# A change to a kernel

A Trainium2 kernel in Tile for eight cores. Each change is traced through the code before it is run; then its result is given, and at the end why.

## The inputs

From the reference program:

~~~python
kernel_name = 'mk_decoder_postln_d1_seqx_r8_faa8b7'
~~~

The reference program's inputs, by name, type and shape, before any split over the cores:

~~~text
x: bfloat16 [8, 256, 128]
ctx_1024: bfloat16 [8, 256, 128]
L0_attn_ln_w: bfloat16 [128]
L0_attn_ln_b: bfloat16 [128]
L0_attn_W_in: bfloat16 [128, 580]
L0_attn_dt_bias: bfloat16 [4]
L0_attn_A_log: bfloat16 [4]
L0_attn_D: bfloat16 [4]
L0_attn_rms_w: bfloat16 [256]
L0_attn_W_out: bfloat16 [256, 128]
L0_xattn_Wq: bfloat16 [128, 128]
L0_xattn_bq: bfloat16 [128]
L0_xattn_Wk: bfloat16 [128, 128]
L0_xattn_bk: bfloat16 [128]
L0_xattn_Wv: bfloat16 [128, 128]
L0_xattn_bv: bfloat16 [128]
L0_xattn_Wo: bfloat16 [128, 128]
L0_xattn_bo: bfloat16 [128]
L0_ffn_gate_kernel: bfloat16 [128, 8]
L0_ffn_w0: bfloat16 [8, 128, 512]
L0_ffn_w1: bfloat16 [8, 128, 512]
L0_ffn_wo: bfloat16 [8, 512, 128]
~~~

## The kernel

This version passes the check below. Lines that stand in the diff are not repeated here, as marked.

~~~python
import numpy as np
import ml_dtypes
from concourse import bass, mybir
F32 = mybir.dt.float32
BF16 = mybir.dt.bfloat16
AF = mybir.ActivationFunctionType
ALU = mybir.AluOpType
PSUM = bass.MemoryType.PSUM
def input_shard_spec():
    return {
# ... lines 11 to 17 stand in the diff
    c[:, C_ID:C_ID + 128] = np.eye(128)
    c[:, C_SL:C_SL + 128] = i[:, None] > i[None, :]
    c[:, C_U:C_U + 128] = i[:, None] <= i[None, :]
    t = np.arange(256, dtype=np.float32)
    inv = (1.0 / 10000.0 ** (np.arange(0, 16, 2, dtype=np.float32) / 16.0)).astype(np.float32)
    ang = t[None, :] * inv[:, None]
    cos = np.ones((32, 256), np.float32)
    sin = np.zeros((32, 256), np.float32)
    cos[0:16:2] = np.cos(ang)
    cos[1:16:2] = np.cos(ang)
    sin[0:16:2] = -np.sin(ang)
    sin[1:16:2] = np.sin(ang)
    c[:, C_TB:C_TB + 256] = 0.5 * np.concatenate([cos, sin, cos, sin], 0)
# ... lines 31 to 36 stand in the diff
    V, S, G, T, SP = nc.vector, nc.scalar, nc.gpsimd, nc.tensor, nc.sync
    out = outs[0]
    ctab = nc.inline_tensor(_consts(), name="ktab")
    with tc.sbuf_pool(name="sb", bufs=1) as sb:
        def st(shape, dt, name):
# ... lines 42 to 90 stand in the diff
            SP.dma_start(out=w1[:, e2, :], in_=ins["L0_ffn_w1"][e2].rearrange("e d f -> d e f"))
            SP.dma_start(out=wo[:, e2], in_=ins["L0_ffn_wo"][e2].rearrange("e (p c) d -> p e c d", p=128))
# ... lines 93 to 123 stand in the diff
            for t in range(2):
                V.tensor_scalar(out=xn[:, t, :], in0=x_sb[:, t, :], scalar1=mv1[:, t, 0:1], scalar2=rs1[:, t:t + 1],
# ... lines 126 to 135 stand in the diff
            for t in range(2):
# ... lines 137 to 147 stand in the diff
            for t in range(2):
                T.matmul(xp[:, t, :], lhsT=hT[:, t * 128:(t + 1) * 128], rhs=WX[:, 256:512], start=True, stop=True)
            zp = ps([128, 2, 256], F32, "zp")
# ... lines 151 to 170 stand in the diff
            PBC = st([128, 2, 256], BF16, "PBC")
            V.scalar_tensor_tensor(out=PBC[:], in0=tb[:], scalar=1.0, in1=bcp[:], op0=ALU.add, op1=ALU.mult)
            V.tensor_tensor(out=PBC[:], in0=PBC[:], in1=cst[:, C_TB:C_TB + 512].rearrange("p (a b) -> p a b", a=2), op=ALU.mult)
            gp = ps([128, 3, 128], F32, "gp")
            T.matmul(gp[:, 0, :], lhsT=PBC[:, 0, 0:128], rhs=PBC[:, 1, 0:128], start=True, stop=True)
            T.matmul(gp[:, 1, :], lhsT=PBC[:, 0, 128:256], rhs=PBC[:, 1, 128:256], start=True, stop=True)
# ... lines 177 to 200 stand in the diff
            S.activation(out=tz[:], in_=zp[:], func=AF.Tanh, scale=0.5)
            sz = st([128, 2, 256], BF16, "sz")
# ... lines 203 to 217 stand in the diff
                    dst = yp[64 * (h % 2):64 * (h % 2) + 64, h // 2, :]
                    hs = slice(h * 64, h * 64 + 64)
                    T.matmul(dst, lhsT=Px[:, lt, hs], rhs=idD[:, h, :], start=True, stop=False)
                    if lt == 0:
                        T.matmul(dst, lhsT=Xc[:, 0, hs], rhs=M[:, 0, h, :], start=False, stop=True)
                    else:
                        T.matmul(dst, lhsT=Xc[:, 1, hs], rhs=M[:, 1, h, :], start=False, stop=False)
                        T.matmul(dst, lhsT=Xc[:, 0, hs], rhs=M[:, 2, h, :], start=False, stop=True)
                V.tensor_tensor(out=yz[:, lt], in0=sz[:, :, lt * 128:(lt + 1) * 128], in1=yp[:], op=ALU.mult)
                V.tensor_tensor(out=sq[:, lt], in0=yz[:, lt], in1=yz[:, lt], op=ALU.mult)
                op_ = ps([128, 132], F32, f"op{lt}")
                for c in range(2):
# ... lines 230 to 388 stand in the diff
~~~

## The check

Each version is built for the chip and then run in the instruction-level simulator with its race detector on. The run must end, and the outputs must be finite and agree with the reference within bounds. A version can fail by a data race, a semaphore race, a deadlock, NaN or inf, wrong values, a read of memory that it has not written, or a refusal by the build. The simulator fills memory that was never written with NaN and refuses most reads of bytes that still belong to an earlier tile. Tile gives a tile its slot at its first write; tiles of one tag take their slots in the order in which the code first writes them, while other ready work may be reordered; a deadlock over slots is found when the kernel is built.

## Change 1, to the kernel above

~~~diff
--- before.py
+++ after.py
@@ -11,7 +11,7 @@
         "x": (("core_a", "core_b", "hbm"), None, None),
         "ctx_1024": (("core_a", "core_b", "hbm"), None, None),
     }
-C_ID, C_SL, C_U, C_TB, C_TC, C_HM, C_END = 0, 128, 256, 384, 640, 896, 900
+C_ID, C_SL, C_U, C_TB, C_TC, C_HM, C_HB, C_END = 0, 128, 256, 384, 640, 896, 900, 916
 def _consts():
     c = np.zeros((128, C_END), np.float32)
     i = np.arange(128)
@@ -31,6 +31,7 @@
     c[:, C_TC:C_TC + 256] = 0.5 * np.concatenate([cos, cos, sin, sin], 0)
     for j in range(4):
         c[:, C_HM + j] = ((i // 8) % 4) == j
+    c[:, C_HB:C_HB + 16] = (i[:, None] // 8) == np.arange(16)[None, :]
     return c.astype(ml_dtypes.bfloat16)
 def kernel(tc, ins, outs):
     nc = tc.nc
@@ -42,49 +43,48 @@
             return sb.tile(shape, dt, name=name)
         x_sb = st([128, 2, 128], BF16, "x_sb")
         cst = st([128, C_END], BF16, "cst")
-        WX = st([128, 644], BF16, "WX")
+        WX = st([128, 580], BF16, "WX")
         lnw = st([128, 1], BF16, "lnw")
         lnb = st([128, 1], BF16, "lnb")
         dtb = st([1, 4], BF16, "dtb")
         alog = st([128, 4], BF16, "alog")
         dsk = st([128, 4], BF16, "dsk")
         ctx = st([128, 2, 128], BF16, "ctx")
-        wkr = st([128, 128], BF16, "wkr")
-        wqr = st([128, 128], BF16, "wqr")
-        wvr = st([128, 128], BF16, "wvr")
-        wor = st([128, 128], BF16, "wor")
+        wr = st([128, 4, 128], BF16, "wr")
         bq = st([128, 1], BF16, "bq")
         bk = st([128, 1], BF16, "bk")
         bv = st([1, 128], BF16, "bv")
         bo = st([1, 128], BF16, "bo")
+        boc = st([128, 1], BF16, "boc")
         rmsw = st([128, 2], BF16, "rmsw")
         wout = st([128, 2, 128], BF16, "wout")
         gate = st([128, 8], BF16, "gate")
         w0 = st([128, 8, 512], BF16, "w0")
         w1 = st([128, 8, 512], BF16, "w1")
         wo = st([128, 8, 4, 128], BF16, "wo")
-        def col(v, n=128):
+        def col(v):
             return v[:].rearrange("(p a) -> p a", a=1)
+        def row(v):
+            return v[:].rearrange("(a p) -> a p", a=1)
         SP.dma_start(out=x_sb[:], in_=ins["x"][0].rearrange("(t p) d -> p t d", p=128))
-        S.dma_start(out=cst[:], in_=ctab[:, :])
-        SP.dma_start(out=WX[:, 0:580], in_=ins["L0_attn_W_in"][:, :])
-        G.dma_start(out=lnw[:], in_=col(ins["L0_attn_ln_w"]))
-        G.dma_start(out=lnb[:], in_=col(ins["L0_attn_ln_b"]))
+        S.dma_start(out=WX[:], in_=ins["L0_attn_W_in"][:, :])
+        SP.dma_start(out=cst[:], in_=ctab[:, :])
         S.dma_start(out=alog[:], in_=ins["L0_attn_A_log"][:].partition_broadcast(128))
-        G.dma_start(out=dtb[:], in_=ins["L0_attn_dt_bias"][:].rearrange("(a p) -> a p", a=1))
-        G.dma_start(out=dsk[:], in_=ins["L0_attn_D"][:].partition_broadcast(128))
+        SP.dma_start(out=lnw[:], in_=col(ins["L0_attn_ln_w"]))
+        S.dma_start(out=lnb[:], in_=col(ins["L0_attn_ln_b"]))
+        SP.dma_start(out=dtb[:], in_=row(ins["L0_attn_dt_bias"]))
+        SP.dma_start(out=dsk[:], in_=ins["L0_attn_D"][:].partition_broadcast(128))
         SP.dma_start(out=ctx[:], in_=ins["ctx_1024"][0].rearrange("(t p) d -> p t d", p=128))
-        SP.dma_start(out=wkr[:], in_=ins["L0_xattn_Wk"][:, :])
-        SP.dma_start(out=wvr[:], in_=ins["L0_xattn_Wv"][:, :])
-        SP.dma_start(out=wqr[:], in_=ins["L0_xattn_Wq"][:, :])
+        for i, nm in enumerate(("Wk", "Wv", "Wq", "Wo")):
+            SP.dma_start(out=wr[:, i, :], in_=ins["L0_xattn_" + nm][:, :])
         SP.dma_start(out=wout[:], in_=ins["L0_attn_W_out"][:, :].rearrange("(c p) d -> p c d", p=128))
-        G.dma_start(out=rmsw[:], in_=ins["L0_attn_rms_w"][:].rearrange("(c p) -> p c", p=128))
-        G.dma_start(out=bk[:], in_=col(ins["L0_xattn_bk"]))
-        G.dma_start(out=bq[:], in_=col(ins["L0_xattn_bq"]))
-        G.dma_start(out=bv[:], in_=ins["L0_xattn_bv"][:].rearrange("(a p) -> a p", a=1))
-        G.dma_start(out=bo[:], in_=ins["L0_xattn_bo"][:].rearrange("(a p) -> a p", a=1))
-        SP.dma_start(out=wor[:], in_=ins["L0_xattn_Wo"][:, :])
+        SP.dma_start(out=rmsw[:], in_=ins["L0_attn_rms_w"][:].rearrange("(c p) -> p c", p=128))
+        SP.dma_start(out=bk[:], in_=col(ins["L0_xattn_bk"]))
+        SP.dma_start(out=bv[:], in_=row(ins["L0_xattn_bv"]))
+        SP.dma_start(out=bq[:], in_=col(ins["L0_xattn_bq"]))
         SP.dma_start(out=gate[:], in_=ins["L0_ffn_gate_kernel"][:, :])
+        SP.dma_start(out=bo[:], in_=row(ins["L0_xattn_bo"]))
+        SP.dma_start(out=boc[:], in_=col(ins["L0_xattn_bo"]))
         for q in range(4):
             e2 = slice(2 * q, 2 * q + 2)
             SP.dma_start(out=w0[:, e2, :], in_=ins["L0_ffn_w0"][e2].rearrange("e d f -> d e f"))
@@ -93,31 +93,59 @@
         ident = cst[:, C_ID:C_ID + 128]
         SLm = cst[:, C_SL:C_SL + 128]
         Um = cst[:, C_U:C_U + 128]
-        TBt = cst[:, C_TB:C_TB + 256]
-        TCt = cst[:, C_TC:C_TC + 256]
-        ones = st([128, 128], BF16, "ones")
-        V.memset(ones[:], 1.0)
         nhalf = st([128, 2], F32, "nhalf")
         V.memset(nhalf[:], -0.5)
         ebase = st([128, 4], F32, "ebase")
         V.memset(ebase[:], float(np.float32(np.e)))
+        ones = st([128, 128], BF16, "ones")
+        V.memset(ones[:], 1.0)
+        mean1 = st([128, 128], BF16, "mean1")
+        V.memset(mean1[:], 1.0 / 128)
+        warm = st([128, 1], F32, "warm")
+        S.activation(out=warm[:], in_=nhalf[:, 0:1], func=AF.Softplus)
+        Vx = st([128, 2, 4, 4, 32], BF16, "Vx")
+        Ox = st([128, 4, 32], BF16, "Ox")
+        G.memset(Vx[:], 0.0)
+        G.memset(Ox[:], 0.0)
+        for j in range(4):
+            G.memset(Ox[:, j, 8 * j:8 * j + 8], 1.0)
         def rsqrt2(dst, src):
             G.tensor_tensor(out=dst, in0=src, in1=nhalf[:, 0:dst.shape[1]], op=ALU.pow)
-        def ln_stats(src_of_t, eps, nm):
-            bst = st([128, 2, 6], F32, nm + "_st")
-            mv = st([128, 2, 2], F32, nm + "_mv")
-            ve = st([128, 2], F32, nm + "_ve")
-            rs = st([128, 2], F32, nm + "_rs")
-            for t in range(2):
-                V.bn_stats(out=bst[:, t, :], in_=src_of_t(t))
-                V.bn_aggr(out=mv[:, t, :], in_=bst[:, t, :])
-            V.tensor_scalar(out=ve[:], in0=mv[:, :, 1], scalar1=eps, scalar2=None, op0=ALU.add)
-            rsqrt2(rs[:], ve[:])
+        def rsqrt_eps(dst, src, eps):
+            V.tensor_scalar(out=dst, in0=src, scalar1=eps, scalar2=None, op0=ALU.add)
+            rsqrt2(dst, dst)
+        def ln1(src, eps, nm):
+            bst = st([128, 6], F32, nm + "_st")
+            mv = st([128, 2], F32, nm + "_mv")
+            rs = st([128, 1], F32, nm + "_rs")
+            V.bn_stats(out=bst[:], in_=src)
+            V.bn_aggr(out=mv[:], in_=bst[:])
+            rsqrt_eps(rs[:], mv[:, 1:2], eps)
             return mv, rs
+        def norm(dst, src, mv, rs):
+            V.tensor_scalar(out=dst, in0=src, scalar1=mv[:, 0:1], scalar2=rs[:], op0=ALU.subtract, op1=ALU.mult)
         with tc.psum_pool(name="pa", bufs=8) as pa:
             def ps(shape, dt=F32, name="p"):
                 return pa.tile(shape, dt, tag="p", name=name)
-            mv1, rs1 = ln_stats(lambda t: x_sb[:, t, :], 1e-6, "l1")
+            bst = st([128, 2, 6], F32, "l1_st")
+            mv1 = st([128, 2, 2], F32, "l1_mv")
+            rs1 = st([128, 2], F32, "l1_rs")
+            for t in range(2):
+                V.bn_stats(out=bst[:, t, :], in_=x_sb[:, t, :])
+                V.bn_aggr(out=mv1[:, t, :], in_=bst[:, t, :])
+            rsqrt_eps(rs1[:], mv1[:, :, 1], 1e-6)
+            b_lhs = st([128, 2, 128], BF16, "b_lhs")
+            for i in range(2):
+                wsl = WX[:, 512 + 32 * i:544 + 32 * i]
+                pr = wsl.rearrange("p (a b) -> p a b", b=2)
+                if i == 0:
+                    dst = b_lhs[:, 0, :].rearrange("p (r s k) -> p s r k", r=2, s=2)
+                else:
+                    dst = b_lhs[:, 1, :].rearrange("p (s r k) -> p s r k", r=2, s=2)
+                V.tensor_copy(out=dst[:, 0], in_=wsl.unsqueeze(1).to_broadcast([128, 2, 32]))
+                dsw = dst[:, 1].rearrange("p r (a b) -> p r a b", b=2)
+                for b in range(2):
+                    V.tensor_copy(out=dsw[:, :, :, b], in_=pr[:, :, 1 - b].unsqueeze(1).to_broadcast([128, 2, 16]))
             xn = st([128, 2, 128], BF16, "xn")
             hT = st([128, 256], BF16, "hT")
             hTp = ps([128, 256], BF16, "hTp")
@@ -126,10 +154,6 @@
                                 op0=ALU.subtract, op1=ALU.mult)
                 T.transpose(hTp[:, t * 128:(t + 1) * 128], xn[:, t, :], ident)
             V.tensor_scalar(out=hT[:], in0=hTp[:], scalar1=lnw[:], scalar2=lnb[:], op0=ALU.mult, op1=ALU.add)
-            pr = WX[:, 512:576].rearrange("p (a b) -> p a b", b=2)
-            sw = WX[:, 580:644].rearrange("p (a b) -> p a b", b=2)
-            G.tensor_copy(out=sw[:, :, 0], in_=pr[:, :, 1])
-            G.tensor_copy(out=sw[:, :, 1], in_=pr[:, :, 0])
             aneg = st([128, 4], F32, "aneg")
             G.tensor_tensor(out=aneg[:], in0=ebase[:], in1=alog[:], op=ALU.pow)
             dtp = ps([128, 2, 4], F32, "dtp")
@@ -137,11 +161,6 @@
                 T.matmul(dtp[:, t, :], lhsT=hT[:, t * 128:(t + 1) * 128], rhs=WX[:, 576:580], start=True, stop=False)
                 T.matmul(dtp[:, t, :], lhsT=ones[0:1, :], rhs=dtb[:], start=False, stop=True)
             bcp = ps([128, 2, 256], F32, "bcp")
-            quad = WX[:, 512:644]
-            b_lhs = st([128, 2, 128], BF16, "b_lhs")
-            for r in range(4):
-                G.tensor_copy(out=b_lhs[:, 0, r * 32:(r + 1) * 32], in_=WX[:, 512 + 68 * (r % 2):544 + 68 * (r % 2)])
-                G.tensor_copy(out=b_lhs[:, 1, r * 32:(r + 1) * 32], in_=WX[:, 544 + 68 * (r // 2):576 + 68 * (r // 2)])
             for i in range(2):
                 T.matmul(bcp[:, i, :], lhsT=b_lhs[:, i, :], rhs=hT[:], start=True, stop=True)
             xp = ps([128, 2, 256], F32, "xp")
@@ -151,20 +170,20 @@
             for c in range(2):
                 T.matmul(zp[:, c, :], lhsT=WX[:, c * 128:(c + 1) * 128], rhs=hT[:], start=True, stop=True)
             dt = st([128, 2, 4], F32, "dt")
-            S.activation(out=dt[:], in_=dtp[:], func=AF.Softplus)
-            a = st([128, 2, 4], F32, "a")
-            V.scalar_tensor_tensor(out=a[:], in0=dt[:], scalar=-1.0, in1=aneg[:].unsqueeze(1).to_broadcast([128, 2, 4]),
+            dti = S.activation(out=dt[:], in_=dtp[:], func=AF.Softplus)
+            ab = st([128, 2, 4], BF16, "ab")
+            V.scalar_tensor_tensor(out=ab[:], in0=dt[:], scalar=-1.0, in1=aneg[:].unsqueeze(1).to_broadcast([128, 2, 4]),
                                    op0=ALU.mult, op1=ALU.mult)
-            ab = st([128, 4], BF16, "ab")
-            V.tensor_copy(out=ab[:], in_=a[:, 0, :])
+            dth = st([128, 2, 4], F32, "dth")
+            V.tensor_scalar(out=dth[:], in0=dt[:], scalar1=0.5, scalar2=None, op0=ALU.mult)
             AU = st([128, 2, 4, 128], BF16, "AU")
             for t in range(2):
-                for h in range(4):
-                    V.tensor_scalar(out=AU[:, t, h, :], in0=Um, scalar1=a[:, t, h:h + 1], scalar2=None, op0=ALU.mult)
+                V.tensor_tensor(out=AU[:, t], in0=Um.unsqueeze(1).to_broadcast([128, 4, 128]),
+                                in1=ab[:, t, :].unsqueeze(2).to_broadcast([128, 4, 128]), op=ALU.mult)
             sg = [ps([128, 4, 128], F32, f"sg{i}") for i in range(3)]
             T.matmul(sg[0][:], lhsT=SLm, rhs=AU[:, 0], start=True, stop=True)
             T.matmul(sg[1][:], lhsT=SLm, rhs=AU[:, 1], start=True, stop=True)
-            T.matmul(sg[2][:], lhsT=SLm, rhs=ab[:].unsqueeze(2).to_broadcast([128, 4, 128]), start=True, stop=False)
+            T.matmul(sg[2][:], lhsT=SLm, rhs=ab[:, 0, :].unsqueeze(2).to_broadcast([128, 4, 128]), start=True, stop=False)
             T.matmul(sg[2][:], lhsT=ones[:], rhs=AU[:, 1], start=False, stop=True)
             tb = st([128, 2, 256], BF16, "tb")
             S.activation(out=tb[:], in_=bcp[:], func=AF.Tanh, scale=0.5)
@@ -177,24 +196,25 @@
             T.matmul(gp[:, 2, :], lhsT=PBC[:, 0, 0:128], rhs=PBC[:, 1, 128:256], start=True, stop=True)
             gs = st([128, 3, 128], BF16, "gs")
             V.tensor_tensor(out=gs[:, 0:2, :], in0=gp[:, 0:2, :], in1=Um.unsqueeze(1).to_broadcast([128, 2, 128]), op=ALU.mult)
-            V.tensor_copy(out=gs[:, 2, :], in_=gp[:, 2, :])
+            S.copy(out=gs[:, 2, :], in_=gp[:, 2, :])
             tx = st([128, 2, 256], BF16, "tx")
+            Px = st([128, 2, 256], BF16, "Px")
+            Xc = st([128, 2, 256], BF16, "Xc")
+            L = st([128, 3, 4, 128], BF16, "L")
+            M = st([128, 3, 4, 128], BF16, "M")
+            S.activation(out=L[:, 0], in_=sg[0][:], func=AF.Exp)
             S.activation(out=tx[:], in_=xp[:], func=AF.Tanh, scale=0.5)
-            Px = st([128, 2, 256], BF16, "Px")
+            V.tensor_tensor(out=M[:, 0], in0=L[:, 0], in1=gs[:, 0, :].unsqueeze(1).to_broadcast([128, 4, 128]), op=ALU.mult)
             V.scalar_tensor_tensor(out=Px[:], in0=tx[:], scalar=1.0, in1=xp[:], op0=ALU.add, op1=ALU.mult)
-            dth = st([128, 2, 4], F32, "dth")
-            V.tensor_scalar(out=dth[:], in0=dt[:], scalar1=0.5, scalar2=None, op0=ALU.mult)
-            Xc = st([128, 2, 256], BF16, "Xc")
-            V.tensor_tensor(out=Xc[:].rearrange("p t (h d) -> p (t h) d", h=4), in0=Px[:].rearrange("p t (h d) -> p (t h) d", h=4),
-                            in1=dth[:].rearrange("p t h -> p (t h)").unsqueeze(2).to_broadcast([128, 8, 64]), op=ALU.mult)
+            for t in range(2):
+                V.tensor_tensor(out=Xc[:, t].rearrange("p (h d) -> p h d", h=4), in0=Px[:, t].rearrange("p (h d) -> p h d", h=4),
+                                in1=dth[:, t, :].unsqueeze(2).to_broadcast([128, 4, 64]), op=ALU.mult)
             idD = st([128, 4, 128], BF16, "idD")
             dskf = st([128, 4], F32, "dskf")
             G.tensor_scalar(out=dskf[:], in0=dsk[:], scalar1=0.5, scalar2=None, op0=ALU.mult)
             for h in range(4):
-                G.tensor_scalar(out=idD[:, h, :], in0=ident, scalar1=dskf[:, h:h + 1], scalar2=None, op0=ALU.mult)
-            L = st([128, 3, 4, 128], BF16, "L")
-            M = st([128, 3, 4, 128], BF16, "M")
-            for i in range(3):
+                S.activation(out=idD[:, h, :], in_=ident, func=AF.Copy, scale=dskf[:, h:h + 1])
+            for i in (1, 2):
                 S.activation(out=L[:, i], in_=sg[i][:], func=AF.Exp)
                 V.tensor_tensor(out=M[:, i], in0=L[:, i], in1=gs[:, i, :].unsqueeze(1).to_broadcast([128, 4, 128]), op=ALU.mult)
             tz = st([128, 2, 256], BF16, "tz")
@@ -203,15 +223,57 @@
             V.scalar_tensor_tensor(out=sz[:], in0=tz[:], scalar=1.0, in1=zp[:], op0=ALU.add, op1=ALU.mult)
             woutw = st([128, 2, 128], BF16, "woutw")
             for c in range(2):
-                G.tensor_scalar(out=woutw[:, c, :], in0=wout[:, c, :], scalar1=rmsw[:, c:c + 1], scalar2=None, op0=ALU.mult)
+                G.tensor_scalar(out=woutw[:, c, :], in0=wout[:, c, :], scalar1=rmsw[:, c:c + 1], scalar2=16.0,
+                                op0=ALU.mult, op1=ALU.mult)
+            x2x = st([128, 2, 128], F32, "x2x")
+            S.activation(out=x2x[:], in_=x_sb[:], func=AF.Copy, scale=2.0)
+            wT = st([128, 4, 128], BF16, "wT")
+            wTp = ps([128, 4, 128], BF16, "wTp")
+            for i in range(4):
+                T.transpose(wTp[:, i, :], wr[:, i, :], ident)
+            S.copy(out=wT[:], in_=wTp[:])
+            cTp = ps([128, 256], BF16, "cTp")
+            cT = st([128, 256], BF16, "cT")
+            for t in range(2):
+                T.transpose(cTp[:, t * 128:(t + 1) * 128], ctx[:, t, :], ident)
+            S.copy(out=cT[:], in_=cTp[:])
+            kp = ps([128, 256], F32, "kp")
+            T.matmul(kp[:], lhsT=wT[:, 0, :], rhs=cT[:], start=True, stop=True)
+            hmf = st([128, 4], F32, "hmf")
+            G.tensor_copy(out=hmf[:], in_=cst[:, C_HM:C_HM + 4])
+            bkm = st([128, 4], F32, "bkm")
+            G.tensor_scalar(out=bkm[:], in0=hmf[:], scalar1=bk[:], scalar2=None, op0=ALU.mult)
+            Kx = st([128, 4, 256], BF16, "Kx")
+            for j in range(4):
+                S.activation(out=Kx[:, j, :], in_=kp[:], func=AF.Identity, scale=hmf[:, j:j + 1], bias=bkm[:, j:j + 1])
+            vp = ps([128, 2, 128], F32, "vp")
+            for t in range(2):
+                T.matmul(vp[:, t, :], lhsT=cT[:, t * 128:(t + 1) * 128], rhs=wT[:, 1, :], start=True, stop=False)
+                T.matmul(vp[:, t, :], lhsT=ones[0:1, :], rhs=bv[:], start=False, stop=True)
+            vs = st([128, 2, 128], BF16, "vs")
+            S.copy(out=vs[:], in_=vp[:])
+            for j in range(4):
+                for t in range(2):
+                    G.tensor_copy(out=Vx[:, t, :, j, 8 * j:8 * j + 8],
+                                  in_=vs[:, t, :].rearrange("p (g j d) -> p g j d", g=4, j=4)[:, :, j, :])
+            identf = st([128, 128], F32, "identf")
+            G.tensor_copy(out=identf[:], in_=ident)
+            gmp = ps([128, 32], F32, "gmp")
+            T.matmul(gmp[:, 0:8], lhsT=mean1[:], rhs=gate[:], start=True, stop=True)
+            Gc = st([128, 8], F32, "Gc")
+            V.tensor_tensor(out=Gc[:], in0=gate[:], in1=gmp[:, 0:8], op=ALU.subtract)
+            Gcb = st([128, 8], BF16, "Gcb")
+            V.tensor_copy(out=Gcb[:], in_=Gc[:])
+            T.matmul(gmp[:, 8:16], lhsT=wr[:, 3, :], rhs=Gcb[:], start=True, stop=True)
+            WG = st([128, 8], BF16, "WG")
+            V.tensor_copy(out=WG[:], in_=gmp[:, 8:16])
             yz = st([128, 2, 2, 128], BF16, "yz")
             sq = st([128, 2, 2, 128], BF16, "sq")
             y1 = st([128, 2, 128], F32, "y1")
-            msq = st([128, 2], F32, "msq")
-            rr = st([128, 2], F32, "rr")
-            x2x = st([128, 2, 128], F32, "x2x")
-            G.tensor_scalar(out=x2x[:], in0=x_sb[:], scalar1=2.0, scalar2=None, op0=ALU.mult)
-            opss = []
+            x1b = st([128, 2, 128], BF16, "x1b")
+            x1T = st([128, 256], BF16, "x1T")
+            QT = st([128, 256], BF16, "QT")
+            mv2, rs2 = [None, None], [None, None]
             for lt in range(2):
                 yp = ps([128, 2, 128], F32, f"yp{lt}")
                 for h in range(4):
@@ -230,159 +292,132 @@
                     T.matmul(op_[:, 128:129], lhsT=sq[:, lt, c, :], rhs=ones[:, 0:1], start=(c == 0), stop=(c == 1))
                 for c in range(2):
                     T.matmul(op_[:, 0:128], lhsT=yz[:, lt, c, :], rhs=woutw[:, c, :], start=(c == 0), stop=(c == 1))
-                V.tensor_scalar(out=msq[:, lt:lt + 1], in0=op_[:, 128:129], scalar1=1.0 / 256, scalar2=4e-6, op0=ALU.mult, op1=ALU.add)
-                rsqrt2(rr[:, lt:lt + 1], msq[:, lt:lt + 1])
-                V.scalar_tensor_tensor(out=y1[:, lt, :], in0=op_[:, 0:128], scalar=rr[:, lt:lt + 1], in1=x2x[:, lt, :],
+                msq = st([128, 1], F32, f"msq{lt}")
+                rr = st([128, 1], F32, f"rr{lt}")
+                V.tensor_scalar(out=msq[:], in0=op_[:, 128:129], scalar1=4e-6 * 256, scalar2=None, op0=ALU.add)
+                rsqrt2(rr[:], msq[:])
+                V.scalar_tensor_tensor(out=y1[:, lt, :], in0=op_[:, 0:128], scalar=rr[:], in1=x2x[:, lt, :],
                                        op0=ALU.mult, op1=ALU.add)
-            mv2, rs2 = ln_stats(lambda t: y1[:, t, :], 1e-5, "l2")
-            x1b = st([128, 2, 128], BF16, "x1b")
-            x1f = st([128, 2, 128], F32, "x1f")
-            x1T = st([128, 256], BF16, "x1T")
-            x1Tp = ps([128, 256], BF16, "x1Tp")
-            for t in range(2):
-                V.tensor_scalar(out=x1b[:, t, :], in0=y1[:, t, :], scalar1=mv2[:, t, 0:1], scalar2=rs2[:, t:t + 1],
-                                op0=ALU.subtract, op1=ALU.mult)
-                T.transpose(x1Tp[:, t * 128:(t + 1) * 128], x1b[:, t, :], ident)
-            V.tensor_copy(out=x1T[:], in_=x1Tp[:])
-            for t in range(2):
-                G.tensor_scalar(out=x1f[:, t, :], in0=y1[:, t, :], scalar1=mv2[:, t, 0:1], scalar2=rs2[:, t:t + 1],
-                                op0=ALU.subtract, op1=ALU.mult)
-            wT = {}
-            for nm, src in (("k", wkr), ("v", wvr), ("q", wqr), ("o", wor)):
-                p = ps([128, 128], BF16, "wTp" + nm)
-                T.transpose(p[:], src[:], ident)
-                wT[nm] = st([128, 128], BF16, "wT" + nm)
-                V.tensor_copy(out=wT[nm][:], in_=p[:])
-            cTp = ps([128, 256], BF16, "cTp")
-            cT = st([128, 256], BF16, "cT")
-            for t in range(2):
-                T.transpose(cTp[:, t * 128:(t + 1) * 128], ctx[:, t, :], ident)
-            V.tensor_copy(out=cT[:], in_=cTp[:])
-            kp = ps([128, 256], F32, "kp")
-            T.matmul(kp[:], lhsT=wT["k"][:], rhs=cT[:], start=True, stop=True)
-            kb = st([128, 256], BF16, "kb")
-            V.tensor_scalar(out=kb[:], in0=kp[:], scalar1=bk[:], scalar2=None, op0=ALU.add)
-            Kx = st([128, 4, 256], BF16, "Kx")
-            for j in range(4):
-                V.tensor_scalar(out=Kx[:, j, :], in0=kb[:], scalar1=cst[:, C_HM + j:C_HM + j + 1], scalar2=None, op0=ALU.mult)
-            vp = ps([128, 2, 128], F32, "vp")
-            for t in range(2):
-                T.matmul(vp[:, t, :], lhsT=cT[:, t * 128:(t + 1) * 128], rhs=wT["v"][:], start=True, stop=False)
-                T.matmul(vp[:, t, :], lhsT=ones[0:1, :], rhs=bv[:], start=False, stop=True)
-            Vx = st([128, 2, 4, 4, 32], BF16, "Vx")
-            Ox = st([128, 4, 32], BF16, "Ox")
-            G.memset(Vx[:], 0.0)
-            G.memset(Ox[:], 0.0)
-            for j in range(4):
-                G.memset(Ox[:, j, 8 * j:8 * j + 8], 1.0)
-                for t in range(2):
-                    V.tensor_copy(out=Vx[:, t, :, j, 8 * j:8 * j + 8],
-                                  in_=vp[:, t, :].rearrange("p (g j d) -> p g j d", g=4, j=4)[:, :, j, :])
-            qp = ps([128, 256], F32, "qp")
-            T.matmul(qp[:], lhsT=wT["q"][:], rhs=x1T[:], start=True, stop=True)
-            QT = st([128, 256], BF16, "QT")
-            V.tensor_scalar(out=QT[:], in0=qp[:], scalar1=bq[:], scalar2=None, op0=ALU.add)
-        OT = st([128, 256], BF16, "OT")
+                mv2[lt], rs2[lt] = ln1(y1[:, lt, :], 1e-5, f"l2{lt}")
+                norm(x1b[:, lt, :], y1[:, lt, :], mv2[lt], rs2[lt])
+                x1Tp = ps([128, 128], BF16, f"x1Tp{lt}")
+                tsl = slice(lt * 128, lt * 128 + 128)
+                T.transpose(x1Tp[:], x1b[:, lt, :], ident)
+                V.tensor_copy(out=x1T[:, tsl], in_=x1Tp[:])
+                qp = ps([128, 128], F32, f"qp{lt}")
+                T.matmul(qp[:], lhsT=wT[:, 2, :], rhs=x1T[:, tsl], start=True, stop=True)
+                V.tensor_scalar(out=QT[:, tsl], in0=qp[:], scalar1=bq[:], scalar2=None, op0=ALU.add)
+            lgx = st([128, 2, 8], F32, "lgx")
+            y1T = st([128, 2, 128], F32, "y1T")
+            for t in range(2):
+                y1Tp = ps([128, 128], F32, f"y1Tp{t}")
+                T.transpose(y1Tp[:], y1[:, t, :], identf[:])
+                V.tensor_copy(out=y1T[:, t, :], in_=y1Tp[:])
+                lgp = ps([128, 8], F32, f"lgp{t}")
+                T.matmul(lgp[:], lhsT=y1T[:, t, :], rhs=Gc[:], start=True, stop=True)
+                V.tensor_scalar(out=lgx[:, t, :], in0=lgp[:], scalar1=rs2[t][:], scalar2=None, op0=ALU.mult)
+        OT = st([128, 2, 128], BF16, "OT")
         isq8 = float(1.0 / np.sqrt(np.float32(8.0)))
         with tc.psum_pool(name="pb", bufs=1, reuse_waits="tile") as pb, tc.sbuf_pool(name="ptp", bufs=4) as ptp:
-            num = pb.tile([128, 256], F32, name="num")
-            den = pb.tile([128, 256], F32, name="den")
-            for j in range(4):
-                for gg in range(2):
-                    sp_ = pb.tile([128, 2, 2, 256], F32, tag="s", bufs=3, name="sp")
-                    for gi in range(2):
-                        g = 2 * gg + gi
-                        for kt in range(2):
-                            T.matmul(sp_[:, gi, kt, :], lhsT=Kx[32 * g:32 * g + 32, j, kt * 128:(kt + 1) * 128],
-                                     rhs=QT[32 * g:32 * g + 32, :], start=True, stop=True)
-                    pt = ptp.tile([128, 2, 2, 256], BF16, tag="pt", name="pt")
-                    S.activation(out=pt[:], in_=sp_[:], func=AF.Exp, scale=isq8)
-                    for kt in range(2):
-                        for gi in range(2):
-                            g = 2 * gg + gi
-                            fl = dict(start=(j == 0 and kt == 0), stop=(j == 3 and kt == 1))
-                            T.matmul(num[32 * g:32 * g + 32, :], lhsT=Vx[:, kt, g, j, :], rhs=pt[:, gi, kt, :],
-                                     tile_position=(0, 32 * g), **fl)
-                            T.matmul(den[32 * g:32 * g + 32, :], lhsT=Ox[:, j, :], rhs=pt[:, gi, kt, :],
-                                     tile_position=(0, 32 * g), **fl)
-            rden = st([128, 256], F32, "rden")
-            V.reciprocal(out=rden[:], in_=den[:])
-            V.tensor_tensor(out=OT[:], in0=rden[:], in1=num[:], op=ALU.mult)
-        with tc.psum_pool(name="pc", bufs=8, reuse_waits="tile") as pc, tc.sbuf_pool(name="mw", bufs=4) as mw:
-            def ps(shape, dt=F32, name="p"):
-                return pc.tile(shape, dt, tag="p", name=name)
-            y2 = st([128, 2, 128], F32, "y2")
-            ap_ = ps([128, 2, 128], F32, "ap")
-            for t in range(2):
-                T.matmul(ap_[:, t, :], lhsT=OT[:, t * 128:(t + 1) * 128], rhs=wT["o"][:], start=True, stop=False)
-                T.matmul(ap_[:, t, :], lhsT=ones[0:1, :], rhs=bo[:], start=False, stop=True)
-                V.tensor_tensor(out=y2[:, t, :], in0=x1f[:, t, :], in1=ap_[:, t, :], op=ALU.add)
-            mv3, rs3 = ln_stats(lambda t: y2[:, t, :], 1e-5, "l3")
-            x2f = st([128, 2, 128], F32, "x2f")
-            xhl = st([128, 2, 2, 128], BF16, "xhl")
-            xT = st([128, 2, 256], BF16, "xT")
-            xTp = ps([128, 2, 256], BF16, "xTp")
-            for t in range(2):
-                V.tensor_scalar(out=x2f[:, t, :], in0=y2[:, t, :], scalar1=mv3[:, t, 0:1], scalar2=rs3[:, t:t + 1],
-                                op0=ALU.subtract, op1=ALU.mult)
-                V.tensor_copy(out=xhl[:, 0, t, :], in_=x2f[:, t, :])
-                V.tensor_tensor(out=xhl[:, 1, t, :], in0=x2f[:, t, :], in1=xhl[:, 0, t, :], op=ALU.subtract)
-                for i in range(2):
-                    T.transpose(xTp[:, i, t * 128:(t + 1) * 128], xhl[:, i, t, :], ident)
-            V.tensor_copy(out=xT[:], in_=xTp[:])
-            lg = ps([128, 2, 8], F32, "lg")
-            lgs = st([128, 2, 8], F32, "lgs")
-            for t in range(2):
-                for i in range(2):
-                    T.matmul(lg[:, t, :], lhsT=xT[:, i, t * 128:(t + 1) * 128], rhs=gate[:], start=(i == 0), stop=(i == 1))
-            V.tensor_copy(out=lgs[:], in_=lg[:])
-            m8 = st([128, 2, 8], F32, "m8")
-            nb = st([128, 2], F32, "nb")
-            tg = st([128, 2, 8], F32, "tg")
-            mk = st([128, 2, 8], F32, "mk")
-            cb = st([128, 2, 8], BF16, "cb")
-            for t in range(2):
-                V.max(out=m8[:, t, :], in_=lgs[:, t, :])
-                V.tensor_scalar(out=nb[:, t:t + 1], in0=m8[:, t, 0:1], scalar1=m8[:, t, 1:2], scalar2=-0.5, op0=ALU.add, op1=ALU.mult)
-                S.activation(out=tg[:, t, :], in_=lgs[:, t, :], func=AF.Tanh, bias=nb[:, t:t + 1])
-                V.tensor_scalar(out=mk[:, t, :], in0=lgs[:, t, :], scalar1=m8[:, t, 1:2], scalar2=0.5, op0=ALU.is_ge, op1=ALU.mult)
-                V.scalar_tensor_tensor(out=cb[:, t, :], in0=tg[:, t, :], scalar=1.0, in1=mk[:, t, :], op0=ALU.add, op1=ALU.mult)
-            op = ps([128, 2, 128], F32, "moe")
-            T.matmul(op[:], lhsT=ident, rhs=xhl[:, 0], start=True, stop=False)
-            T.matmul(op[:], lhsT=ident, rhs=xhl[:, 1], start=False, stop=False)
-            for e in range(8):
-                cbp = ps([128, 256], F32, "cbp")
-                for t in range(2):
-                    T.matmul(cbp[:, t * 128:(t + 1) * 128], lhsT=cb[:, t, e:e + 1].to_broadcast([128, 128]), rhs=ident,
-                             start=True, stop=True)
-                xe = mw.tile([128, 256], BF16, tag="xe", name="xe")
-                V.tensor_tensor(out=xe[:], in0=xT[:, 0, :], in1=cbp[:], op=ALU.mult)
+            num = pb.tile([128, 2, 128], F32, name="num")
+            den = pb.tile([128, 2, 128], F32, name="den")
+            for t in range(2):
+                tsl = slice(t * 128, t * 128 + 128)
+                for jj in range(2):
+                    for gg in range(2):
+                        sp_ = pb.tile([128, 2, 2, 2, 128], F32, tag="s", bufs=2, name="sp")
+                        for ji in range(2):
+                            for kt in range(2):
+                                for gi in range(2):
+                                    g, j = 2 * gg + gi, 2 * jj + ji
+                                    T.matmul(sp_[:, gi, ji, kt, :], lhsT=Kx[32 * g:32 * g + 32, j, kt * 128:(kt + 1) * 128],
+                                             rhs=QT[32 * g:32 * g + 32, tsl], start=True, stop=True)
+                        pt = ptp.tile([128, 2, 2, 2, 128], BF16, tag="pt", name="pt")
+                        S.activation(out=pt[:], in_=sp_[:], func=AF.Exp, scale=isq8)
+                        for ji in range(2):
+                            for kt in range(2):
+                                for gi in range(2):
+                                    g, j = 2 * gg + gi, 2 * jj + ji
+                                    fl = dict(start=(j == 0 and kt == 0), stop=(j == 3 and kt == 1))
+                                    T.matmul(num[32 * g:32 * g + 32, t, :], lhsT=Vx[:, kt, g, j, :], rhs=pt[:, gi, ji, kt, :],
+                                             tile_position=(0, 32 * g), **fl)
+                                    T.matmul(den[32 * g:32 * g + 32, t, :], lhsT=Ox[:, j, :], rhs=pt[:, gi, ji, kt, :],
+                                             tile_position=(0, 32 * g), **fl)
+                rden = ptp.tile([128, 128], F32, tag="rden", name="rden")
+                V.reciprocal(out=rden[:], in_=den[:, t, :])
+                V.tensor_tensor(out=OT[:, t, :], in0=rden[:], in1=num[:, t, :], op=ALU.mult)
+        res = st([128, 2, 128], BF16, "res")
+        with tc.psum_pool(name="pc", bufs=1, reuse_waits="tile") as pc, tc.sbuf_pool(name="mw", bufs=4) as mw:
+            ops_ = [pc.tile([128, 128], F32, name=f"moe{t}") for t in range(2)]
+            def pg(shape, dt=F32, name="g"):
+                return pc.tile(shape, dt, tag="g", bufs=2, name=name)
+            xT = st([128, 2, 128], BF16, "xT")
+            xe = st([128, 2, 8, 128], BF16, "xe")
+            def route(t):
+                ap_ = pg([128, 136], F32, "ap")
+                T.matmul(ap_[:, 0:128], lhsT=ident, rhs=x1b[:, t, :], start=True, stop=False)
+                T.matmul(ap_[:, 0:128], lhsT=ones[0:1, :], rhs=bo[:], start=False, stop=False)
+                T.matmul(ap_[:, 0:128], lhsT=OT[:, t, :], rhs=wT[:, 3, :], start=False, stop=True)
+                T.matmul(ap_[:, 128:136], lhsT=boc[:].to_broadcast([128, 128]), rhs=Gcb[:], start=True, stop=False)
+                T.matmul(ap_[:, 128:136], lhsT=OT[:, t, :], rhs=WG[:], start=False, stop=True)
+                mv3, rs3 = ln1(ap_[:, 0:128], 1e-5, f"l3{t}")
+                lgs = st([128, 8], F32, f"lgs{t}")
+                V.tensor_tensor(out=lgs[:], in0=lgx[:, t, :], in1=ap_[:, 128:136], op=ALU.add)
+                m8 = st([128, 8], F32, f"m8{t}")
+                V.max(out=m8[:], in_=lgs[:])
+                nb = st([128, 1], F32, f"nb{t}")
+                V.tensor_scalar(out=nb[:], in0=m8[:, 0:1], scalar1=m8[:, 1:2], scalar2=0.5, op0=ALU.add, op1=ALU.mult)
+                mk = st([128, 8], F32, f"mk{t}")
+                V.tensor_scalar(out=mk[:], in0=lgs[:], scalar1=m8[:, 1:2], scalar2=0.5, op0=ALU.is_ge, op1=ALU.mult)
+                x2b = st([128, 128], BF16, f"x2b{t}")
+                norm(x2b[:], ap_[:, 0:128], mv3, rs3)
+                d8 = st([128, 8], F32, f"d8{t}")
+                V.tensor_scalar(out=d8[:], in0=lgs[:], scalar1=nb[:], scalar2=rs3[:], op0=ALU.subtract, op1=ALU.mult)
+                xTp = pg([128, 128], BF16, "xTp")
+                T.transpose(xTp[:], x2b[:], ident)
+                V.tensor_copy(out=xT[:, t, :], in_=xTp[:])
+                tg = st([128, 8], F32, f"tg{t}")
+                S.activation(out=tg[:], in_=d8[:], func=AF.Tanh)
+                cb = st([128, 8], BF16, f"cb{t}")
+                V.scalar_tensor_tensor(out=cb[:], in0=tg[:], scalar=1.0, in1=mk[:], op0=ALU.add, op1=ALU.mult)
                 for hf in range(2):
-                    h1 = ps([128, 2, 256], F32, "h1")
-                    h2 = ps([128, 2, 256], F32, "h2")
-                    for ci in range(2):
-                        c = hf * 2 + ci
-                        T.matmul(h1[:, ci, :], lhsT=w0[:, e, c::4], rhs=xT[:, 0, :], start=True, stop=True)
-                    for ci in range(2):
-                        c = hf * 2 + ci
-                        T.matmul(h2[:, ci, :], lhsT=w1[:, e, c::4], rhs=xe[:], start=True, stop=True)
-                    sl = mw.tile([128, 2, 256], BF16, tag="sl", name="sl")
+                    cbp = pg([128, 4, 128], F32, "cbp")
+                    for e in range(4):
+                        T.matmul(cbp[:, e, :], lhsT=cb[:, 4 * hf + e:4 * hf + e + 1].to_broadcast([128, 128]), rhs=ident,
+                                 start=True, stop=True)
+                    V.tensor_tensor(out=xe[:, t, 4 * hf:4 * hf + 4, :], in0=xT[:, t, :].unsqueeze(1).to_broadcast([128, 4, 128]),
+                                    in1=cbp[:], op=ALU.mult)
+                T.matmul(ops_[t][:], lhsT=ident, rhs=x2b[:], start=True, stop=False)
+            def experts(t):
+                for e in range(8):
+                    h1 = pc.tile([128, 4, 128], F32, tag="h", bufs=4, name="h1")
+                    h2 = pc.tile([128, 4, 128], F32, tag="h", bufs=4, name="h2")
+                    for c in range(4):
+                        T.matmul(h1[:, c, :], lhsT=w0[:, e, c::4], rhs=xT[:, t, :], start=True, stop=True)
+                    for c in range(4):
+                        T.matmul(h2[:, c, :], lhsT=w1[:, e, c::4], rhs=xe[:, t, e, :], start=True, stop=True)
+                    sl = mw.tile([128, 4, 128], BF16, tag="sl", name="sl")
                     S.activation(out=sl[:], in_=h1[:], func=AF.Silu)
-                    it = mw.tile([128, 2, 256], BF16, tag="it", name="it")
+                    it = mw.tile([128, 4, 128], BF16, tag="it", name="it")
                     V.tensor_tensor(out=it[:], in0=sl[:], in1=h2[:], op=ALU.mult)
-                    for ci in range(2):
-                        c = hf * 2 + ci
-                        for t in range(2):
-                            T.matmul(op[:, t, :], lhsT=it[:, ci, t * 128:(t + 1) * 128], rhs=wo[:, e, c, :],
-                                     start=False, stop=(e == 7 and c == 3 and t == 1))
-            mv4, rs4 = ln_stats(lambda t: op[:, t, :], 1e-5, "l4")
-            res = st([128, 2, 128], BF16, "res")
-            for t in range(2):
-                V.tensor_scalar(out=res[:, t, :], in0=op[:, t, :], scalar1=mv4[:, t, 0:1], scalar2=rs4[:, t:t + 1],
-                                op0=ALU.subtract, op1=ALU.mult)
-            every = st([128, 8, 2, 128], BF16, "every")
-            with tc.collective(replica_groups=[list(range(8))], shared_outs=[every[:]], sems=1) as cc:
-                (recv,) = cc.sems
-                inc = cc.remote_dma_broadcast_einops(every[:], res[:], remote_sem=recv, repeat="R p t d -> S p R t d")
-                cc.wait_inc(recv, inc, acquire=[every[:]])
-            nc.sync.dma_start(out=out[:, :, :].rearrange("r (t p) d -> p r t d", p=128), in_=every[:])
+                    for c in range(4):
+                        T.matmul(ops_[t][:], lhsT=it[:, c, :], rhs=wo[:, e, c, :], start=False, stop=(e == 7 and c == 3))
+            def final(t):
+                mv4, rs4 = ln1(ops_[t][:], 1e-5, f"l4{t}")
+                norm(res[:, t, :], ops_[t][:], mv4, rs4)
+            route(0)
+            experts(0)
+            route(1)
+            experts(1)
+            final(0)
+            final(1)
+        every = [st([128, 8, 128], BF16, f"every{t}") for t in range(2)]
+        with tc.collective(replica_groups=[list(range(8))], shared_outs=[every[0][:], every[1][:]], sems=2) as cc:
+            incs = []
+            for t in range(2):
+                incs.append(cc.remote_dma_broadcast_einops(every[t][:], res[:, t, :], remote_sem=cc.sems[t],
+                                                           repeat="R p d -> S p R d"))
+            for t in range(2):
+                cc.wait_inc(cc.sems[t], incs[t], acquire=[every[t][:]])
+        for t in range(2):
+            nc.sync.dma_start(out=out[:, t * 128:(t + 1) * 128, :].rearrange("r p d -> p r d"), in_=every[t][:])
~~~

### Trace

1. Diff hunks.
 - Constants: `C_HB` added, `C_END` 916.
 - Loads: `WX` becomes 580 wide, four weights move into `wr`, `boc` is new, and the small loads go from G to SP/S.
 - Helpers: `mean1`, `warm`, early `Vx`/`Ox` memsets, `rsqrt_eps`, `ln1`, `norm`.
 - LN1 and `b_lhs`: `b_lhs` is now built by V through rearranged views.
 - Decay: `ab` is bf16 [128,2,4], and `AU` is made by two broadcast multiplies.
 - Mixing: `gs`, `Xc`, `idD` and the order of `L`/`M`.
 - Middle: weight transposes, K/V preparation, `Gc`, `Gcb`, `WG` (PSUM tag "p", 8 slots).
 - `lt` loop: LN2, transpose and Q per half, then fp32 `lgp`.
 - Attention: loops by `t`, with `s` at bufs=2.
 - MoE: `moe0/1`, "g" 2, "h" 4.
 - Collective: two broadcasts on two semaphores.

2. Constants and loads. 900+16 = 916, matching the new `C_HB` slice; nothing printed reads those columns. `WX` ends at 576+4 = 580 and the columns at 580:644 have no printed reader left. Each of `wr[:, 0..3]` is filled by the loop Wk, Wv, Wq, Wo; the later uses are `wT[:,0]` for K, `wT[:,1]` for V, `wT[:,2]` for Q, `wT[:,3]` for output. Indices agree. No moved load casts or accumulates, so HWDGE queues may carry them.

3. `b_lhs`. The old row 0 took columns 512, 580, 512, 580: B, swapped B, B, swapped B. The new view `(r s k)` indexed at s=0 fills blocks 0 and 2, and s=1 fills 1 and 3: the same. Old row 1 was C, C, swapped, swapped; `(s r k)` gives blocks 0,1 and 2,3. With b=0 the source is `pr[:, :, 1]`, so pairs swap. All 256 columns are written before `bcp`.

4. LN helpers. `rsqrt_eps` writes `dst` on V, then G raises it in place; `nhalf[:, 0:dst.shape[1]]` is 2 wide for `rs1` and 1 for the others. G touches only SBUF. `rs[:]` in `norm` is [128,1] fp32, the same dtype as `mv[:, 0:1]`, so the two pointer scalars agree.

5. Decay. The old `AU` was bf16(Um*a) with Um 0 or 1, that is bf16(a); the new one multiplies by bf16 `ab`: equal. `sg[2]` uses `ab[:, 0, :]`, as before. `dth` is made before `Xc`.

6. PSUM tag "p", in first-write order: hTp, dtp, bcp, xp, zp, sg0, sg1, sg2, gp, wTp, cTp, kp, vp, gmp, yp0, op0, x1Tp0, qp0, and so on. Does a tile need a slot whose last reader comes later? Counting eight back in this order, gp pairs with hTp, wTp with dtp, cTp with bcp, kp with xp, vp with zp (last read by `sz`, earlier), gmp with sg0, yp0 with sg1, op0 with sg2, x1Tp0 with gp. In the second half, yp1 pairs with cTp, op1 with kp (after four `Kx` reads), x1Tp1 with vp, qp1 with gmp. In each pair the release precedes the later tile in code and depends on nothing after it. No cycle.

7. K and V. The old value was (kp+bk)*hm; the new one is hm*kp + hm*bk through Identity with `bkm`. Equal. `vs` is copied out of PSUM by S, so G reads SBUF. `Vx` gets memset before the G copies, and the views are [128,4,8] on both sides.

8. RMS. Old: (sum/256+4e-6)^-0.5. New: (sum+256·4e-6)^-0.5 with 16 folded into `woutw`. 1/sqrt(256) is 1/16, so the product is unchanged.

9. Router algebra. `mean1` at 1/128 gives column means, so `Gc` sums to zero in each column. Hence LN2's mean drops out: x1·Gc = rs2·(y1·Gc), which is `lgx`. The attention part is O·Wo^T·Gc, and `matmul(lhsT=wr[:, 3, :], rhs=Gcb)` gives Wo^T·Gcb. The bias is `boc` broadcast times `Gcb`. The positive factor rs3 leaves the top two alone and enters `d8`; (l0-nb)·rs3 is half the logit gap, as before. fp32 operands pair with fp32: `y1T` with `Gc`, `y1` with `identf`. Rounding of `Gcb`/`WG` touches only the attention part and the bias, and `OT` already was bf16. A top-two flip stays a small numeric risk; no printed line bounds it.

10. `gmp`: the second `start=True` at columns 8:16 clears bits, not data; columns 0:8 are complete and `Gc` is an ancestor of `Gcb`. Closed.

11. Attention banks. `sp_` is 8·128·4 = 4096 bytes, two banks; two bufs make 4, plus `num` and `den`: 6. Index gi selects the bank, so each row tile g has its own bank within a tile, satisfying the Trainium skill's PSUM page, which forbids two row tiles in one bank at once. `start` hits at j=0, kt=0 and `stop` at j=3, kt=1, per quadrant. At t=1 the `start` clears the bits of t=0 columns: is that group finished? Its last matmul is earlier on TensorE, and a t=1 `sp_` needs the slot freed by the exp for t=0, jj=1. V's read of `den[:, 0, :]` shares a bank with T's t=1 writes; Tile orders two engines on one bank of a tensor.

12. `ap_`: columns 0:128 take three matmuls, the last needing `OT`; then 128:136 begins with `start=True` on operands ready early. Hoisted between them, it would clear the first group's bits and lose the residual. Within a tensor, two TensorE instructions on one bank keep queue order, and the unchanged-order `dtp` groups, where t=1's opening matmul follows one needing `dtb`, have the same form. As written, the first group is complete before the clear.

13. MoE. Banks 2+2+4 = 8. "g" order is ap, xTp, cbp, cbp, then ap for t=1; each reader precedes the next claimant. `ops_[t]` opens with `ident·x2b` and closes at e=7, c=3 in its own bank. `xe[:, t]` has both halves written by hf=0,1. bf16 `x1b`/`x2b` replace the fp32 or high-low residuals, a relative error near 2^-9 per element.

14. `idD`: Copy with a fp32 [128,1] scale. The scalar engine takes pointer scales; no pointer bias is given.

15. Collective. Each broadcast increments its own semaphore and each wait acquires its own `every[t]`; no increment is shared. `res[:, t]` is written by `final(t)` beforehand. The output views are both [128,8,128].

16. Weighing: no certain fault was met. The riskiest access is the second `start=True` in `ap_`, closed by queue order within a bank; next come routing flips through bf16 `WG`. The expectation is a pass.

Verdict before the run: it passes the check (chance of passing: 77 in 100).

### Result

The version passed the check.

## Why change 1 passed

A near version read memory that it had not written, or went out of bounds:

~~~text
concourse.bass_interp.WorkerFailure: Worker process crashed during simulation: 1 (exit code 1), 2 (exit code 1), 3 (exit code 1), 4 (exit code 1), 5 (exit code 1), 6 (exit code 1), 7 (exit code 1), 8 (exit code 1)
Worker 1 raised RuntimeError: Attempt to read data for sbuf tensor wT_277 (id: 65) accessed memory that's uninitialized
(The other workers' errors are in this exception's `raised`, and on stderr.)
~~~

From that version to this one:

~~~diff
--- before.py
+++ after.py
@@ -228,4 +228,44 @@
             x2x = st([128, 2, 128], F32, "x2x")
             S.activation(out=x2x[:], in_=x_sb[:], func=AF.Copy, scale=2.0)
+            wT = st([128, 4, 128], BF16, "wT")
+            wTp = ps([128, 4, 128], BF16, "wTp")
+            for i in range(4):
+                T.transpose(wTp[:, i, :], wr[:, i, :], ident)
+            S.copy(out=wT[:], in_=wTp[:])
+            cTp = ps([128, 256], BF16, "cTp")
+            cT = st([128, 256], BF16, "cT")
+            for t in range(2):
+                T.transpose(cTp[:, t * 128:(t + 1) * 128], ctx[:, t, :], ident)
+            S.copy(out=cT[:], in_=cTp[:])
+            kp = ps([128, 256], F32, "kp")
+            T.matmul(kp[:], lhsT=wT[:, 0, :], rhs=cT[:], start=True, stop=True)
+            hmf = st([128, 4], F32, "hmf")
+            G.tensor_copy(out=hmf[:], in_=cst[:, C_HM:C_HM + 4])
+            bkm = st([128, 4], F32, "bkm")
+            G.tensor_scalar(out=bkm[:], in0=hmf[:], scalar1=bk[:], scalar2=None, op0=ALU.mult)
+            Kx = st([128, 4, 256], BF16, "Kx")
+            for j in range(4):
+                S.activation(out=Kx[:, j, :], in_=kp[:], func=AF.Identity, scale=hmf[:, j:j + 1], bias=bkm[:, j:j + 1])
+            vp = ps([128, 2, 128], F32, "vp")
+            for t in range(2):
+                T.matmul(vp[:, t, :], lhsT=cT[:, t * 128:(t + 1) * 128], rhs=wT[:, 1, :], start=True, stop=False)
+                T.matmul(vp[:, t, :], lhsT=ones[0:1, :], rhs=bv[:], start=False, stop=True)
+            vs = st([128, 2, 128], BF16, "vs")
+            S.copy(out=vs[:], in_=vp[:])
+            for j in range(4):
+                for t in range(2):
+                    G.tensor_copy(out=Vx[:, t, :, j, 8 * j:8 * j + 8],
+                                  in_=vs[:, t, :].rearrange("p (g j d) -> p g j d", g=4, j=4)[:, :, j, :])
+            identf = st([128, 128], F32, "identf")
+            G.tensor_copy(out=identf[:], in_=ident)
+            gmp = ps([128, 32], F32, "gmp")
+            T.matmul(gmp[:, 0:8], lhsT=mean1[:], rhs=gate[:], start=True, stop=True)
+            Gc = st([128, 8], F32, "Gc")
+            V.tensor_tensor(out=Gc[:], in0=gate[:], in1=gmp[:, 0:8], op=ALU.subtract)
+            Gcb = st([128, 8], BF16, "Gcb")
+            V.tensor_copy(out=Gcb[:], in_=Gc[:])
+            T.matmul(gmp[:, 8:16], lhsT=wr[:, 3, :], rhs=Gcb[:], start=True, stop=True)
+            WG = st([128, 8], BF16, "WG")
+            V.tensor_copy(out=WG[:], in_=gmp[:, 8:16])
             yz = st([128, 2, 2, 128], BF16, "yz")
             sq = st([128, 2, 2, 128], BF16, "sq")
@@ -234,5 +274,4 @@
             x1T = st([128, 256], BF16, "x1T")
             QT = st([128, 256], BF16, "QT")
-            wT = st([128, 4, 128], BF16, "wT")
             mv2, rs2 = [None, None], [None, None]
             for lt in range(2):
@@ -269,43 +308,4 @@
                 T.matmul(qp[:], lhsT=wT[:, 2, :], rhs=x1T[:, tsl], start=True, stop=True)
                 V.tensor_scalar(out=QT[:, tsl], in0=qp[:], scalar1=bq[:], scalar2=None, op0=ALU.add)
-            wTp = ps([128, 4, 128], BF16, "wTp")
-            for i in range(4):
-                T.transpose(wTp[:, i, :], wr[:, i, :], ident)
-            S.copy(out=wT[:], in_=wTp[:])
-            cTp = ps([128, 256], BF16, "cTp")
-            cT = st([128, 256], BF16, "cT")
-            for t in range(2):
-                T.transpose(cTp[:, t * 128:(t + 1) * 128], ctx[:, t, :], ident)
-            S.copy(out=cT[:], in_=cTp[:])
-            kp = ps([128, 256], F32, "kp")
-            T.matmul(kp[:], lhsT=wT[:, 0, :], rhs=cT[:], start=True, stop=True)
-            hmf = st([128, 4], F32, "hmf")
-            G.tensor_copy(out=hmf[:], in_=cst[:, C_HM:C_HM + 4])
-            bkm = st([128, 4], F32, "bkm")
-            G.tensor_scalar(out=bkm[:], in0=hmf[:], scalar1=bk[:], scalar2=None, op0=ALU.mult)
-            Kx = st([128, 4, 256], BF16, "Kx")
-            for j in range(4):
-                S.activation(out=Kx[:, j, :], in_=kp[:], func=AF.Identity, scale=hmf[:, j:j + 1], bias=bkm[:, j:j + 1])
-            vp = ps([128, 2, 128], F32, "vp")
-            for t in range(2):
-                T.matmul(vp[:, t, :], lhsT=cT[:, t * 128:(t + 1) * 128], rhs=wT[:, 1, :], start=True, stop=False)
-                T.matmul(vp[:, t, :], lhsT=ones[0:1, :], rhs=bv[:], start=False, stop=True)
-            vs = st([128, 2, 128], BF16, "vs")
-            S.copy(out=vs[:], in_=vp[:])
-            for j in range(4):
-                for t in range(2):
-                    G.tensor_copy(out=Vx[:, t, :, j, 8 * j:8 * j + 8],
-                                  in_=vs[:, t, :].rearrange("p (g j d) -> p g j d", g=4, j=4)[:, :, j, :])
-            identf = st([128, 128], F32, "identf")
-            G.tensor_copy(out=identf[:], in_=ident)
-            gmp = ps([128, 32], F32, "gmp")
-            T.matmul(gmp[:, 0:8], lhsT=mean1[:], rhs=gate[:], start=True, stop=True)
-            Gc = st([128, 8], F32, "Gc")
-            V.tensor_tensor(out=Gc[:], in0=gate[:], in1=gmp[:, 0:8], op=ALU.subtract)
-            Gcb = st([128, 8], BF16, "Gcb")
-            V.tensor_copy(out=Gcb[:], in_=Gc[:])
-            T.matmul(gmp[:, 8:16], lhsT=wr[:, 3, :], rhs=Gcb[:], start=True, stop=True)
-            WG = st([128, 8], BF16, "WG")
-            V.tensor_copy(out=WG[:], in_=gmp[:, 8:16])
             lgx = st([128, 2, 8], F32, "lgx")
             y1T = st([128, 2, 128], F32, "y1T")
~~~

The place that could most easily have broken is `wT`. Inside the `lt` loop `T.matmul(qp[:], lhsT=wT[:, 2, :], rhs=x1T[:, tsl], start=True, stop=True)` reads it, although K, V and Q preparation used to be separate from that stage.

In the passing version `S.copy(out=wT[:], in_=wTp[:])` is traced before the loop. The tile therefore has a writer when the first `qp` read is recorded, and Tile makes that matmul wait for the copy.

In the near version `wT` was allocated before the loop, but the four transposes and the copy stood after it. No earlier write existed for the read to depend on, and the later copy could only be ordered after it. The simulator stopped with `Attempt to read data for sbuf tensor wT_277 (id: 65) accessed memory that's uninitialized`. The message names the tensor and no instruction; the reader is likely the `lt` = 0 `qp` matmul, the first one that reads `wT` in code order.

The deciding rule, that dependencies follow the order in which the code writes and reads a tile and that a plain matmul may not read never-written memory, comes from the code order and the message. Moving the whole block also puts the writers of `Gc`, `Gcb`, `WG`, `Kx` and `Vx` earlier, but inside the block each write still stands before its reads, and their printed reads outside the block come after the loop in both versions.

The trace in hindsight. Step 6 came nearest to deciding it: its order places wTp, kp, vp and gmp ahead of yp0, which is the placement that matters, and its pairs recount correctly counting eight back. Yet it used that order only to rule out a cycle. Step 2 checked the indices of `wT[:,2]`, and no step asked whether `S.copy(out=wT[:]...)` precedes the `qp` read, so the access that could break was never named.

Step 16 chose the second `start=True` in `ap_`. Steps 11 and 12 leaned on Tile's ordering within a bank. The result settles the routing-flip doubt of step 9 and the bf16 residual doubt of step 13 for the tested inputs. A chip was not run.

To carry over. When a block that fills a tile is moved relative to a loop that reads it, check that the writing instruction, and not merely the tile's allocation, stands before the first read in code order.
